# Embedding gather landing area: two alternating halves by tile parity, with matching changes to the gather loop and the transposes

A Trainium2 kernel in raw Bass, reviewed for correctness before it was run.

## The reference

~~~python
import numpy as np
import jax
import jax.numpy as jnp
def _softmax(x, axis=-1):
    return jax.nn.softmax(x, axis=axis)
def _gelu(x):
    return jax.nn.gelu(x, approximate=True)
def _silu(x):
    return jax.nn.silu(x)
def _sigmoid(x):
    return jax.nn.sigmoid(x)
def _layernorm(x, axis=-1, eps=1e-05):
    m = jnp.mean(x, axis=axis, keepdims=True)
    v = jnp.var(x, axis=axis, keepdims=True)
    return (x - m) / jnp.sqrt(v + eps)
def _scatter_add(tgt, idx, src, axis=0):
    return tgt.at[idx].add(src)
def _segment_sum(src, seg, n):
    return jax.ops.segment_sum(src, seg, n)
kernel_name = 'mk_dlrm_tower_d1_rec_r8_3b22b2'
def setup_inputs(seed: int=0):
    np.random.seed(seed)
    _w = jnp.asarray
    def _rec_inputs():
        import jax
        import jax.numpy as jnp
        _tk = jax.random.key(seed)
        dense_ctx = jax.random.normal(jax.random.fold_in(_tk, 190), (2048, 16), jnp.float32)
        ids = jnp.stack([jax.random.randint(jax.random.fold_in(_tk, 200 + f), (2048,), 0, v, jnp.int32) for f, v in enumerate([1000, 12500, 1250, 125000, 12500, 1000, 1000, 12500, 1250, 12500, 1250, 12500, 12500, 12500, 1250, 1000, 12500, 12500, 1000, 1000, 1000, 1000, 1000, 1000, 1000, 1000, 1000])], axis=1)
        tbl_0 = 0.05 * jax.random.normal(jax.random.fold_in(_tk, 500 + 0), (1000, 128), jnp.float32)
        tbl_1 = 0.05 * jax.random.normal(jax.random.fold_in(_tk, 500 + 1), (12500, 128), jnp.float32)
        tbl_2 = 0.05 * jax.random.normal(jax.random.fold_in(_tk, 500 + 2), (1250, 128), jnp.float32)
        tbl_3 = 0.05 * jax.random.normal(jax.random.fold_in(_tk, 500 + 3), (125000, 128), jnp.float32)
        tbl_4 = 0.05 * jax.random.normal(jax.random.fold_in(_tk, 500 + 4), (12500, 128), jnp.float32)
        tbl_5 = 0.05 * jax.random.normal(jax.random.fold_in(_tk, 500 + 5), (1000, 128), jnp.float32)
        tbl_6 = 0.05 * jax.random.normal(jax.random.fold_in(_tk, 500 + 6), (1000, 128), jnp.float32)
        tbl_7 = 0.05 * jax.random.normal(jax.random.fold_in(_tk, 500 + 7), (12500, 128), jnp.float32)
        tbl_8 = 0.05 * jax.random.normal(jax.random.fold_in(_tk, 500 + 8), (1250, 128), jnp.float32)
        tbl_9 = 0.05 * jax.random.normal(jax.random.fold_in(_tk, 500 + 9), (12500, 128), jnp.float32)
        tbl_10 = 0.05 * jax.random.normal(jax.random.fold_in(_tk, 500 + 10), (1250, 128), jnp.float32)
        tbl_11 = 0.05 * jax.random.normal(jax.random.fold_in(_tk, 500 + 11), (12500, 128), jnp.float32)
        tbl_12 = 0.05 * jax.random.normal(jax.random.fold_in(_tk, 500 + 12), (12500, 128), jnp.float32)
        tbl_13 = 0.05 * jax.random.normal(jax.random.fold_in(_tk, 500 + 13), (12500, 128), jnp.float32)
        tbl_14 = 0.05 * jax.random.normal(jax.random.fold_in(_tk, 500 + 14), (1250, 128), jnp.float32)
        tbl_15 = 0.05 * jax.random.normal(jax.random.fold_in(_tk, 500 + 15), (1000, 128), jnp.float32)
        tbl_16 = 0.05 * jax.random.normal(jax.random.fold_in(_tk, 500 + 16), (12500, 128), jnp.float32)
        tbl_17 = 0.05 * jax.random.normal(jax.random.fold_in(_tk, 500 + 17), (12500, 128), jnp.float32)
        tbl_18 = 0.05 * jax.random.normal(jax.random.fold_in(_tk, 500 + 18), (1000, 128), jnp.float32)
        tbl_19 = 0.05 * jax.random.normal(jax.random.fold_in(_tk, 500 + 19), (1000, 128), jnp.float32)
        tbl_20 = 0.05 * jax.random.normal(jax.random.fold_in(_tk, 500 + 20), (1000, 128), jnp.float32)
        tbl_21 = 0.05 * jax.random.normal(jax.random.fold_in(_tk, 500 + 21), (1000, 128), jnp.float32)
        tbl_22 = 0.05 * jax.random.normal(jax.random.fold_in(_tk, 500 + 22), (1000, 128), jnp.float32)
        tbl_23 = 0.05 * jax.random.normal(jax.random.fold_in(_tk, 500 + 23), (1000, 128), jnp.float32)
        tbl_24 = 0.05 * jax.random.normal(jax.random.fold_in(_tk, 500 + 24), (1000, 128), jnp.float32)
        tbl_25 = 0.05 * jax.random.normal(jax.random.fold_in(_tk, 500 + 25), (1000, 128), jnp.float32)
        tbl_26 = 0.05 * jax.random.normal(jax.random.fold_in(_tk, 500 + 26), (1000, 128), jnp.float32)
        _rk = jax.random.fold_in(_tk, 7)
        W_top1 = 0.0161733 * jax.random.normal(jax.random.fold_in(_tk, 801), (3823, 512), jnp.float32)
        W_top2 = 0.0441942 * jax.random.normal(jax.random.fold_in(_tk, 802), (512, 256), jnp.float32)
        W_top3 = 0.0625 * jax.random.normal(jax.random.fold_in(_tk, 803), (256, 1), jnp.float32)
        b_top1 = jnp.zeros((512,), jnp.float32)
        b_top2 = jnp.zeros((256,), jnp.float32)
        return (dense_ctx, ids, tbl_0, tbl_1, tbl_2, tbl_3, tbl_4, tbl_5, tbl_6, tbl_7, tbl_8, tbl_9, tbl_10, tbl_11, tbl_12, tbl_13, tbl_14, tbl_15, tbl_16, tbl_17, tbl_18, tbl_19, tbl_20, tbl_21, tbl_22, tbl_23, tbl_24, tbl_25, tbl_26, W_top1, b_top1, W_top2, b_top2, W_top3)
    dense_ctx, ids, tbl_0, tbl_1, tbl_2, tbl_3, tbl_4, tbl_5, tbl_6, tbl_7, tbl_8, tbl_9, tbl_10, tbl_11, tbl_12, tbl_13, tbl_14, tbl_15, tbl_16, tbl_17, tbl_18, tbl_19, tbl_20, tbl_21, tbl_22, tbl_23, tbl_24, tbl_25, tbl_26, W_top1, b_top1, W_top2, b_top2, W_top3 = _rec_inputs()
    def _L0_rec_setup():
        import jax, jax.numpy as jnp
        import numpy as np
        NUM_FEATURES = 27
        FEATURE_DIM = 128
        BATCH = 2048
        _TRIU_I, _TRIU_J = np.triu_indices(NUM_FEATURES, k=1)
        key = jax.random.key(seed)
        embeddings = jax.random.normal(key, (BATCH, NUM_FEATURES, FEATURE_DIM), dtype=jnp.float32)
        return {'embeddings': embeddings}
    _L0_rec_all = _L0_rec_setup()
    _L0_rec_in = {k: v for k, v in _L0_rec_all.items() if k in ()}
    del _L0_rec_all
    return {'dense_ctx': dense_ctx, 'ids': ids, 'tbl_0': tbl_0, 'tbl_1': tbl_1, 'tbl_2': tbl_2, 'tbl_3': tbl_3, 'tbl_4': tbl_4, 'tbl_5': tbl_5, 'tbl_6': tbl_6, 'tbl_7': tbl_7, 'tbl_8': tbl_8, 'tbl_9': tbl_9, 'tbl_10': tbl_10, 'tbl_11': tbl_11, 'tbl_12': tbl_12, 'tbl_13': tbl_13, 'tbl_14': tbl_14, 'tbl_15': tbl_15, 'tbl_16': tbl_16, 'tbl_17': tbl_17, 'tbl_18': tbl_18, 'tbl_19': tbl_19, 'tbl_20': tbl_20, 'tbl_21': tbl_21, 'tbl_22': tbl_22, 'tbl_23': tbl_23, 'tbl_24': tbl_24, 'tbl_25': tbl_25, 'tbl_26': tbl_26, 'W_top1': W_top1, 'b_top1': b_top1, 'W_top2': W_top2, 'b_top2': b_top2, 'W_top3': W_top3}
def reference(dense_ctx, ids, tbl_0, tbl_1, tbl_2, tbl_3, tbl_4, tbl_5, tbl_6, tbl_7, tbl_8, tbl_9, tbl_10, tbl_11, tbl_12, tbl_13, tbl_14, tbl_15, tbl_16, tbl_17, tbl_18, tbl_19, tbl_20, tbl_21, tbl_22, tbl_23, tbl_24, tbl_25, tbl_26, W_top1, b_top1, W_top2, b_top2, W_top3):
    import jax
    import jax.numpy as jnp
    def _L0_rec_ref(embeddings):
        import jax, jax.numpy as jnp
        import numpy as np
        NUM_FEATURES = 27
        FEATURE_DIM = 128
        BATCH = 2048
        _TRIU_I, _TRIU_J = np.triu_indices(NUM_FEATURES, k=1)
        B = embeddings.shape[0]
        interactions = jnp.einsum('bfd,bgd->bfg', embeddings, embeddings)
        flat_interactions = interactions[:, _TRIU_I, _TRIU_J]
        flat_embeddings = embeddings.reshape(B, -1)
        return jnp.concatenate([flat_embeddings, flat_interactions], axis=1)
    e = jnp.stack([tbl_0[ids[:, 0]], tbl_1[ids[:, 1]], tbl_2[ids[:, 2]], tbl_3[ids[:, 3]], tbl_4[ids[:, 4]], tbl_5[ids[:, 5]], tbl_6[ids[:, 6]], tbl_7[ids[:, 7]], tbl_8[ids[:, 8]], tbl_9[ids[:, 9]], tbl_10[ids[:, 10]], tbl_11[ids[:, 11]], tbl_12[ids[:, 12]], tbl_13[ids[:, 13]], tbl_14[ids[:, 14]], tbl_15[ids[:, 15]], tbl_16[ids[:, 16]], tbl_17[ids[:, 17]], tbl_18[ids[:, 18]], tbl_19[ids[:, 19]], tbl_20[ids[:, 20]], tbl_21[ids[:, 21]], tbl_22[ids[:, 22]], tbl_23[ids[:, 23]], tbl_24[ids[:, 24]], tbl_25[ids[:, 25]], tbl_26[ids[:, 26]]], axis=1)
    z = _L0_rec_ref(e)
    z = z.reshape(z.shape[0], -1)
    h = jnp.concatenate([z, dense_ctx], axis=1)
    h = jnp.maximum(h @ W_top1 + b_top1, 0.0)
    h = jnp.maximum(h @ W_top2 + b_top2, 0.0)
    y = h @ W_top3
    return y
_drawn_inputs = setup_inputs
def setup_inputs(seed=0):
    import zlib
    import numpy as np
    out = dict(_drawn_inputs(seed))
    spreads = {'b_top1': (0.0, 0.1), 'b_top2': (0.0, 0.1)}
    factors = {}
    for name, (base, spread) in spreads.items():
        noise = np.random.default_rng([zlib.crc32(name.encode()), seed]).standard_normal(out[name].shape)
        drawn = base * np.exp(spread * noise) if base else spread * noise
        out[name] = jnp.asarray(drawn.astype(out[name].dtype))
    for name, factor in factors.items():
        out[name] = (out[name] * factor).astype(out[name].dtype)
    return out
~~~

## The kernel before

This version passed the check below.

~~~python
import concourse.bass as bass
from concourse import mybir
from contextlib import ExitStack
def dlrm_tower_kernel(nc, dense_ctx, ids, tables, w_top1, b_top1, w_top2, b_top2, w_top3, out):
    fp32 = mybir.dt.float32
    fp32r = mybir.dt.float32r
    i32 = mybir.dt.int32
    ALU = mybir.AluOpType
    ACT = mybir.ActivationFunctionType
    P = 128
    BATCH, NF = ids.shape
    D = tables[0].shape[1]
    NCTX = dense_ctx.shape[1]
    K1, H1 = w_top1.shape
    H2 = w_top2.shape[1]
    TILES = BATCH // P
    NPAIR = NF * (NF - 1) // 2
    NCOL = NPAIR + NCTX + 1
    assert D == P and K1 == NF * D + NCOL - 1 and H1 == 512 and BATCH % P == 0
    GF = 4
    GROUPS = [list(range(f, min(f + GF, NF))) for f in range(0, NF, GF)]
    NG = len(GROUPS)
    COL_CHUNKS = [(c, min(P, NCOL - c)) for c in range(0, NCOL, P)]
    NCC = len(COL_CHUNKS)
    FULL = NCOL // P
    REST = NCOL - FULL * P
    K2 = H1 // P
    PER = H1 // H2
    STAGES = 6
    Q = 32
    NJ = P // Q
    GE = NF + 1
    XW = 2 * GE
    QB = 2
    UNITS = Q // QB
    BANKS = 3
    ctx = ExitStack()
    with ctx:
        def sb(name, shape, dt=fp32):
            return ctx.enter_context(nc.sbuf_tensor(name, shape, dt))
        def ps(name, shape):
            return ctx.enter_context(nc.psum_tensor(name, shape, fp32))
        def sem(name):
            return ctx.enter_context(nc.semaphore(name))
        w_hi = sb("w_hi", [P, NF, H1], fp32r)
        w_lo = sb("w_lo", [P, NF, H1], fp32r)
        w_cols = sb("w_cols", [P, NCC, H1])
        w_2 = sb("w_2", [P, K2, H2])
        emb_x = sb("emb_x", [P, 2, P, Q], fp32r)
        emb = sb("emb", [P, NF * D])
        g_buf = sb("g_buf", [P, 2 * Q * XW])
        gram = sb("gram", [P, NF, NF])
        cols = sb("cols", [P, NCOL])
        ctx_rows = sb("ctx_rows", [P, TILES, NCTX])
        cols_t = sb("cols_t", [P, NCC * P])
        h1 = sb("h1", [P, H1])
        h1_t = sb("h1_t", [P, H1])
        h2 = sb("h2", [P, H2])
        b2_rows = sb("b2_rows", [P, H2])
        w3_rows = sb("w3_rows", [P, H2])
        ident = sb("ident", [P, P])
        idx = sb("idx", [P, TILES, NF], i32)
        y = sb("y", [P, TILES])
        g_raw = g_buf[:, 0:Q * XW].rearrange("p (q n) -> p q n", n=XW)
        g_turned = g_buf[:, Q * XW:2 * Q * XW].rearrange("p (n f) -> p n f", f=Q)
        stage = g_buf[:, 0:STAGES * H1].rearrange("p (s n) -> p s n", s=STAGES)
        ps_t = ps("ps_t", [P, 2, GF * P])
        ps_acc = ps("ps_acc", [P, 2, H1])
        ps_gram = ps("ps_gram", [P, BANKS, 512])
        ps_late = ps("ps_late", [P, 512])
        s_ids = sem("s_ids")
        s_ctx = sem("s_ctx")
        s_const = sem("s_const")
        s_w_raw = [sem(f"s_w_raw{s}") for s in range(STAGES)]
        s_w_late = sem("s_w_late")
        s_gather = [sem(f"s_gather{g}") for g in range(NG)]
        s_zero = sem("s_zero")
        s_ident = sem("s_ident")
        s_pads = sem("s_pads")
        s_ones = sem("s_ones")
        s_w_hi = sem("s_w_hi")
        s_w_lo = sem("s_w_lo")
        s_pe_t = sem("s_pe_t")
        s_emb_hi = sem("s_emb_hi")
        s_emb_lo = sem("s_emb_lo")
        s_emb_mm = sem("s_emb_mm")
        s_gram = sem("s_gram")
        s_act_raw = sem("s_act_raw")
        s_dve_raw = sem("s_dve_raw")
        s_turned = sem("s_turned")
        s_sum = sem("s_sum")
        s_cols = sem("s_cols")
        s_cols_t = sem("s_cols_t")
        s_cols_out = sem("s_cols_out")
        s_acc = sem("s_acc")
        s_h1 = sem("s_h1")
        s_h1_t = sem("s_h1_t")
        s_h1_out = sem("s_h1_out")
        s_l2 = sem("s_l2")
        s_h2 = sem("s_h2")
        s_y = sem("s_y")
        s_stored = sem("s_stored")
        def emb_part(part, f):
            return emb_x[:, part, :, f]
        def group_part(part, g):
            return emb_x[:, part, :, GROUPS[g][0]:GROUPS[g][-1] + 1]
        def turned_bank(n, g):
            return ps_t[:, n % 2, 0:GF * P].rearrange("p (b f) -> p b f", f=GF)[:, :, 0:len(GROUPS[g])]
        def gram_weights(q):
            return emb_x[:, 0, NJ * q:NJ * (q + 1), :].rearrange("p j f -> p (j f)")
        def gram_stream(q):
            return emb_x[:, :, NJ * q:NJ * (q + 1), 0:GE].rearrange("p x j f -> p j x f")
        def raw_blocks(t, j, k):
            rows = slice(j * Q, (j + 1) * Q)
            bank = (UNITS * t + k) % BANKS
            source = ps_gram[rows, bank, 0:QB * NJ * XW].rearrange("p (q n) -> p q n", q=QB)
            return g_raw[rows, k * QB:(k + 1) * QB, :], source[:, :, j * XW:(j + 1) * XW]
        block = ctx.enter_context(nc.Block())
        @block.sync
        def _(sp):
            def load_weights(c):
                s = c % STAGES
                if c >= STAGES:
                    sp.wait_ge(s_w_lo, c - STAGES + 1)
                sp.dma_start(stage[:, s, :], w_top1[c * P:(c + 1) * P, :]).then_inc(s_w_raw[s], 16)
            sp.dma_start(idx[:, :, :].rearrange("p t f -> p (t f)"),
                         ids.rearrange("(p t) f -> p (t f)", t=TILES)).then_inc(s_ids, 16)
            for c in range(NF):
                load_weights(c)
            sp.dma_start(w_cols[:, 0:FULL, :], w_top1[NF * D:(NF + FULL) * D, :].rearrange(
                "(c p) n -> p c n", p=P)).then_inc(s_w_late, 16)
            sp.dma_start(w_cols[0:REST - 1, FULL, :], w_top1[(NF + FULL) * D:K1, :]
                         ).then_inc(s_w_late, 16)
            sp.dma_start(w_cols[REST - 1:REST, FULL, :], b_top1.rearrange("(o n) -> o n", o=1)
                         ).then_inc(s_w_late, 16)
            sp.dma_start(w_2[:, :, :], w_top2.rearrange("(k p) n -> p k n", p=P)
                         ).then_inc(s_w_late, 16)
            rows = dense_ctx.rearrange("(q j t) c -> j q (t c)", j=NJ, t=TILES)
            for j in range(NJ):
                sp.dma_start(ctx_rows[j * Q:(j + 1) * Q, :, :].rearrange("p t c -> p (t c)"),
                             rows[j, :, :]).then_inc(s_ctx, 16)
            sp.wait_ge(s_y, TILES)
            sp.dma_start(out.rearrange("(p t) o -> p (t o)", t=TILES),
                         y[:, :]).then_inc(s_stored, 16)
            sp.wait_ge(s_stored, 16)
        @block.gpsimd
        def _(pool):
            pool.memset(ident[:, :], 0.0).then_inc(s_zero, 1)
            pool.wait_ge(s_zero, 1)
            pool.affine_select(out=ident[:, :], in_=ident[:, :], compare_op=ALU.not_equal, fill=1.0,
                               base=0, pattern=[[-1, P]], channel_multiplier=1).then_inc(s_ident, 1)
            pool.wait_ge(s_ids, 16)
            for t in range(TILES):
                for g in range(NG):
                    if t > 0:
                        pool.wait_ge(s_pe_t, NG * (t - 1) + g + 1)
                    for f in GROUPS[g]:
                        pool.indirect_dma_start(
                            out=emb[:, f * D:(f + 1) * D], out_offset=None, in_=tables[f],
                            in_offset=bass.IndirectOffsetOnAxis(ap=idx[:, t, f:f + 1], axis=0)
                        ).then_inc(s_gather[g], 16)
        @block.tensor
        def _(pe):
            def turn_group(t, g):
                n = NG * t + g
                pe.wait_ge(s_gather[g], (t + 1) * 16 * len(GROUPS[g]))
                if n >= 2:
                    pe.wait_ge(s_emb_lo, n - 1)
                for i, f in enumerate(GROUPS[g]):
                    last = pe.transpose(turned_bank(n, g)[:, :, i], emb[:, f * D:(f + 1) * D],
                                        ident[:, :])
                last.then_inc(s_pe_t, 1)
            def multiply(t, f):
                g = f // GF
                if f == 0 and t >= 2:
                    pe.wait_ge(s_h1, t - 1)
                if f == GROUPS[g][0]:
                    pe.wait_ge(s_emb_lo, NG * t + g + 1)
                    if t == 0:
                        pe.wait_ge(s_w_lo, GROUPS[g][-1] + 1)
                acc = ps_acc[:, t % 2, :]
                pe.matmul(acc, emb_part(0, f), w_hi[:, f, :], start=(f == 0), stop=False)
                pe.matmul(acc, emb_part(0, f), w_lo[:, f, :], start=False, stop=False)
                last = pe.matmul(acc, emb_part(1, f), w_hi[:, f, :], start=False, stop=False)
                if f == GROUPS[g][-1]:
                    last.then_inc(s_emb_mm, 1)
            def multiply_group(t, g):
                for f in GROUPS[g]:
                    multiply(t, f)
            def gram_unit(t, k):
                if k == 0:
                    pe.wait_ge(s_emb_lo, NG * t + NG)
                    if t == 0:
                        pe.wait_ge(s_pads, 1)
                n = UNITS * t + k
                if n >= BANKS:
                    m = n - BANKS
                    if m % 2 == 0:
                        pe.wait_ge(s_act_raw, m // 2 + 1)
                    else:
                        pe.wait_ge(s_dve_raw, m // 2 + 1)
                for i in range(QB):
                    q = k * QB + i
                    last = pe.matmul(
                        ps_gram[:, n % BANKS, i * NJ * XW:(i + 1) * NJ * XW],
                        gram_weights(q), gram_stream(q), start=True, stop=True)
                last.then_inc(s_gram, 1)
            def turn_columns(t):
                pe.wait_ge(s_cols, t + 1)
                if t > 0:
                    pe.wait_ge(s_h2, t)
                if t == 0:
                    pe.wait_ge(s_ones, 1)
                for n, (c, k) in enumerate(COL_CHUNKS):
                    turned = ps_late[0:k, n * P:(n + 1) * P].rearrange("p (q j) -> p j q", j=NJ)
                    last = pe.transpose(turned, cols[:, c:c + k], ident[:, :])
                last.then_inc(s_cols_t, 1)
            def multiply_columns(t):
                pe.wait_ge(s_cols_out, t + 1)
                if t == 0:
                    pe.wait_ge(s_w_late, 64)
                for n, (c, k) in enumerate(COL_CHUNKS):
                    last = pe.matmul(ps_acc[:, t % 2, :], cols_t[0:k, n * P:(n + 1) * P],
                                     w_cols[0:k, n, :], start=False, stop=(n == NCC - 1))
                last.then_inc(s_acc, 1)
            def turn_h1(t):
                pe.wait_ge(s_h1, t + 1)
                for k in range(K2):
                    last = pe.transpose(ps_late[:, k * P:(k + 1) * P], h1[:, k * P:(k + 1) * P],
                                        ident[:, :])
                last.then_inc(s_h1_t, 1)
            def layer_2(t):
                pe.wait_ge(s_h1_out, t + 1)
                for k in range(K2):
                    last = pe.matmul(ps_late[:, 0:H2], h1_t[:, k * P:(k + 1) * P], w_2[:, k, :],
                                     start=(k == 0), stop=(k == K2 - 1))
                last.then_inc(s_l2, 1)
            BEFORE_UNIT = [2, 1, 1, 0, 1, 1, 0, 1, 1, 0, 1, 1, 0, 1, 0, 0]
            assert len(BEFORE_UNIT) == UNITS and sum(BEFORE_UNIT) == NF - 4 * GF
            pe.wait_ge(s_ident, 1)
            turn_group(0, 0)
            turn_group(0, 1)
            for t in range(TILES):
                multiply_group(t, 0)
                turn_group(t, 2)
                multiply_group(t, 1)
                turn_group(t, 3)
                multiply_group(t, 2)
                if t > 0:
                    turn_columns(t - 1)
                turn_group(t, 4)
                if t > 0:
                    multiply_columns(t - 1)
                multiply_group(t, 3)
                turn_group(t, 5)
                if t > 0:
                    turn_h1(t - 1)
                turn_group(t, 6)
                f = 4 * GF
                for k in range(UNITS):
                    for _ in range(BEFORE_UNIT[k]):
                        multiply(t, f)
                        f += 1
                    gram_unit(t, k)
                    if t + 1 < TILES and k in (8, 12):
                        turn_group(t + 1, (k - 8) // 4)
                if t > 0:
                    layer_2(t - 1)
            t = TILES - 1
            turn_columns(t)
            multiply_columns(t)
            turn_h1(t)
            layer_2(t)
        @block.scalar
        def _(act):
            def split_weights(c):
                act.wait_ge(s_w_raw[c % STAGES], 16 * (c // STAGES + 1))
                act.activation(w_hi[:, c, :], stage[:, c % STAGES, :],
                               ACT.Copy).then_inc(s_w_hi, 1)
            def split_group(t, g):
                n = NG * t + g
                act.wait_ge(s_pe_t, n + 1)
                if t > 0:
                    act.wait_ge(s_emb_mm, n - NG + 1)
                    act.wait_ge(s_gram, UNITS * t)
                act.activation(group_part(0, g), turned_bank(n, g),
                               ACT.Copy).then_inc(s_emb_hi, 1)
            def take_columns(t):
                act.wait_ge(s_cols_t, t + 1)
                if t > 0:
                    act.wait_ge(s_acc, t)
                act.activation(cols_t[:, 0:FULL * P], ps_late[:, 0:FULL * P], ACT.Copy)
                act.activation(cols_t[0:REST, FULL * P:NCC * P], ps_late[0:REST, FULL * P:NCC * P],
                               ACT.Copy).then_inc(s_cols_out, 1)
            def relu_h1(t):
                act.wait_ge(s_acc, t + 1)
                if t > 0:
                    act.wait_ge(s_h1_t, t)
                act.activation(h1[:, :], ps_acc[:, t % 2, :], ACT.Relu).then_inc(s_h1, 1)
            def take_h1(t):
                act.wait_ge(s_h1_t, t + 1)
                if t > 0:
                    act.wait_ge(s_l2, t)
                act.activation(h1_t[:, :], ps_late[:, :], ACT.Copy).then_inc(s_h1_out, 1)
            def take_blocks(t, k):
                act.wait_ge(s_gram, UNITS * t + k + 1)
                if k == 0:
                    if t == 0:
                        act.wait_ge(s_w_lo, NF)
                    else:
                        act.wait_ge(s_turned, t)
                for j in range(NJ):
                    target, source = raw_blocks(t, j, k)
                    last = act.activation(target, source, ACT.Copy)
                last.then_inc(s_act_raw, 1)
            act.dma_start(b2_rows[:, :], b_top2.partition_broadcast(P)).then_inc(s_const, 16)
            act.dma_start(w3_rows[:, :],
                          w_top3.rearrange("k o -> (k o)").partition_broadcast(P)
                          ).then_inc(s_const, 16)
            for t in range(TILES):
                for g in range(NG):
                    if t == 0:
                        for c in GROUPS[g]:
                            split_weights(c)
                    split_group(t, g)
                    if t > 0 and g == 3:
                        take_columns(t - 1)
                    if t > 0 and g == 4:
                        relu_h1(t - 1)
                    if t > 0 and g == 5:
                        take_h1(t - 1)
                for k in range(0, UNITS, 2):
                    take_blocks(t, k)
            take_columns(TILES - 1)
            relu_h1(TILES - 1)
            take_h1(TILES - 1)
        @block.vector
        def _(dve):
            def split_weights(c):
                dve.wait_ge(s_w_hi, c + 1)
                dve.tensor_tensor(w_lo[:, c, :], stage[:, c % STAGES, :],
                                  w_hi[:, c, :].bitcast(fp32),
                                  ALU.subtract).then_inc(s_w_lo, 1)
            def split_group(t, g):
                n = NG * t + g
                dve.wait_ge(s_emb_hi, n + 1)
                dve.tensor_tensor(group_part(1, g), turned_bank(n, g),
                                  group_part(0, g).bitcast(fp32),
                                  ALU.subtract).then_inc(s_emb_lo, 1)
            def take_blocks(t, k):
                dve.wait_ge(s_gram, UNITS * t + k + 1)
                if t == 0 and k == 1:
                    dve.wait_ge(s_w_lo, NF)
                for j in range(NJ):
                    target, source = raw_blocks(t, j, k)
                    last = dve.tensor_copy(target, source)
                last.then_inc(s_dve_raw, 1)
            def turn_blocks(t):
                dve.wait_ge(s_act_raw, UNITS // 2 * (t + 1))
                dve.wait_ge(s_dve_raw, UNITS // 2 * (t + 1))
                dve.transpose(g_turned.rearrange("p n f -> p (n f)"),
                              g_raw.rearrange("p q n -> p n q")).then_inc(s_turned, 1)
            def add_parts(t):
                dve.wait_ge(s_turned, t + 1)
                dve.tensor_tensor(gram[:, :, :], g_turned[:, 0:NF, 0:NF],
                                  g_turned[:, GE:GE + NF, 0:NF], ALU.add).then_inc(s_sum, 1)
            def pack_pairs(t, f_from, f_to):
                if f_from == 0:
                    dve.wait_ge(s_sum, t + 1)
                    if t == 0:
                        dve.wait_ge(s_ctx, 16 * NJ)
                    else:
                        dve.wait_ge(s_cols_t, t)
                    dve.tensor_copy(cols[:, NPAIR:NPAIR + NCTX], ctx_rows[:, t, :])
                for f in range(f_from, f_to):
                    c = f * (NF - 1) - f * (f - 1) // 2
                    last = dve.tensor_tensor(cols[:, c:c + NF - 1 - f], gram[:, f + 1:NF, f],
                                             g_turned[:, GE + f, f + 1:NF], ALU.add)
                if f_to == NF - 1:
                    last.then_inc(s_cols, 1)
            def layer_3(t):
                if t == 0:
                    dve.wait_ge(s_const, 32)
                dve.wait_ge(s_l2, t + 1)
                dve.tensor_tensor(h2[:, :], ps_late[:, 0:H2], b2_rows[:, :],
                                  ALU.add).then_inc(s_h2, 1)
                dve.wait_ge(s_h2, t + 1)
                dve.scalar_tensor_tensor(out=h2[:, :], in0=h2[:, :], scalar=0.0,
                                         in1=w3_rows[:, :], op0=ALU.max, op1=ALU.mult,
                                         accum_out=y[:, t:t + 1]).then_inc(s_y, 1)
            dve.memset(emb_x[:, :, :, NF:Q].bitcast(fp32), 0.0).then_inc(s_pads, 1)
            dve.memset(cols[:, NCOL - 1:NCOL], 1.0).then_inc(s_ones, 1)
            for t in range(TILES):
                for g in range(NG):
                    if t == 0:
                        for c in GROUPS[g]:
                            split_weights(c)
                    split_group(t, g)
                    if t > 0:
                        if g == 0:
                            turn_blocks(t - 1)
                        if g == 1:
                            add_parts(t - 1)
                            pack_pairs(t - 1, 0, 10)
                        if g == 2:
                            pack_pairs(t - 1, 10, NF - 1)
                            if t > 1:
                                layer_3(t - 2)
                for k in range(1, UNITS, 2):
                    take_blocks(t, k)
            t = TILES - 1
            turn_blocks(t)
            add_parts(t)
            layer_3(t - 1)
            pack_pairs(t, 0, NF - 1)
            layer_3(t)
N_TABLES = 27
_INS = (["dense_ctx", "ids"] + [f"tbl_{i}" for i in range(N_TABLES)]
        + ["W_top1", "b_top1", "W_top2", "b_top2", "W_top3"])
def kernel(**inputs):
    import numpy as np
    import concourse.bacc as bacc
    from concourse.bass_utils import run_bass_kernel_spmd
    nc = bacc.Bacc("TRN2", target_bir_lowering=False, num_devices=1)
    arrays, aps = {}, {}
    for name in _INS:
        a = np.ascontiguousarray(inputs[name])
        arrays[f"in_{name}"] = a
        aps[name] = nc.dram_tensor(f"in_{name}", a.shape, mybir.dt.from_np(a.dtype),
                                   kind="ExternalInput").ap()
    batch = inputs["ids"].shape[0]
    out = nc.dram_tensor("out", (batch, 1), mybir.dt.float32, kind="ExternalOutput").ap()
    dlrm_tower_kernel(nc, aps["dense_ctx"], aps["ids"], [aps[f"tbl_{i}"] for i in range(N_TABLES)],
                      aps["W_top1"], aps["b_top1"], aps["W_top2"], aps["b_top2"], aps["W_top3"], out)
    r = run_bass_kernel_spmd(nc, [arrays], core_ids=[0])
    return r.results[0]["out"]
~~~

## The change

The raw gathered embedding rows in `emb` get a second copy, picked by `t % 2`, so GpSimd can fetch the rows of the next tile while TensorE still transposes those of the current one. The gather loop now waits for the transposes of tile `t - 2` rather than `t - 1`, because that is the last tile that used the same half. TensorE reads the half that belongs to its tile. The aim is to hide the latency of the 27 indirect gathers per tile; the arithmetic is untouched.

~~~diff
--- before.py
+++ after.py
@@ -46,9 +46,9 @@
         w_lo = sb("w_lo", [P, NF, H1], fp32r)
         w_cols = sb("w_cols", [P, NCC, H1])
         w_2 = sb("w_2", [P, K2, H2])
         emb_x = sb("emb_x", [P, 2, P, Q], fp32r)
-        emb = sb("emb", [P, NF * D])
+        emb = sb("emb", [P, 2, NF * D])
         g_buf = sb("g_buf", [P, 2 * Q * XW])
         gram = sb("gram", [P, NF, NF])
         cols = sb("cols", [P, NCOL])
         ctx_rows = sb("ctx_rows", [P, TILES, NCTX])
@@ -151,13 +151,13 @@
                                base=0, pattern=[[-1, P]], channel_multiplier=1).then_inc(s_ident, 1)
             pool.wait_ge(s_ids, 16)
             for t in range(TILES):
                 for g in range(NG):
-                    if t > 0:
-                        pool.wait_ge(s_pe_t, NG * (t - 1) + g + 1)
+                    if t > 1:
+                        pool.wait_ge(s_pe_t, NG * (t - 2) + g + 1)
                     for f in GROUPS[g]:
                         pool.indirect_dma_start(
-                            out=emb[:, f * D:(f + 1) * D], out_offset=None, in_=tables[f],
+                            out=emb[:, t % 2, f * D:(f + 1) * D], out_offset=None, in_=tables[f],
                             in_offset=bass.IndirectOffsetOnAxis(ap=idx[:, t, f:f + 1], axis=0)
                         ).then_inc(s_gather[g], 16)
         @block.tensor
         def _(pe):
@@ -166,9 +166,9 @@
                 pe.wait_ge(s_gather[g], (t + 1) * 16 * len(GROUPS[g]))
                 if n >= 2:
                     pe.wait_ge(s_emb_lo, n - 1)
                 for i, f in enumerate(GROUPS[g]):
-                    last = pe.transpose(turned_bank(n, g)[:, :, i], emb[:, f * D:(f + 1) * D],
+                    last = pe.transpose(turned_bank(n, g)[:, :, i], emb[:, t % 2, f * D:(f + 1) * D],
                                         ident[:, :])
                 last.then_inc(s_pe_t, 1)
             def multiply(t, f):
                 g = f // GF
~~~

## The check

The check is the build for the chip, then a run in the instruction-level simulator with its race detector on. The run must end, and the outputs must be finite and agree with the reference within bounds. The ways it can end:

A. it passes
B. a data race: two accesses to the same memory (SBUF, PSUM or DRAM) that nothing orders, a PSUM bank conflict among them
C. a semaphore race: a wait that different increments can meet, or an increment or clear that is not ordered with a wait and can change what the wait sees
D. deadlock or hang: instructions wait on each other for ever, whether the build finds the cycle, the simulator stops, or the run times out
E. NaN or inf turns up in an output or on the way
F. wrong values: finite, but they differ from the reference by more than the check allows
G. a read of memory that was never written or still holds another tile's data, or an access out of bounds
H. the build refuses the kernel: no space, an operand or instruction that the hardware rules do not allow, or a check of the builder such as low-precision accumulation
I. the chip stops the program with an error

## The review, before the run

**Space.** `emb` grows from 13824 to 27648 bytes per partition. The largest entries:
- `w_hi` and `w_lo`: 110592 together
- `emb_x`: 32768
- `emb`: 27648
- `g_buf`: 14336
- `w_cols`: 6144
- `w_2`: 4096

With the small tensors the total is about 212004 bytes. The Trainium skill's SBUF page leaves about 208 KiB, or 212992 bytes, after the descriptor scratch. It fits with under 1 KiB to spare. PSUM is unchanged.

**Shapes and layout.** `emb[:, t % 2, f * D:(f + 1) * D]` is still 128 partitions by 128 contiguous fp32 values. The gather and the transpose use the same parity and slice, so no unwritten bytes are named. Safe.

**Reuse of a half (write after read).** Gathers for tile t overwrite what the transposes of tile t-2 read. `pool.wait_ge(s_pe_t, NG * (t - 2) + g + 1)` covers this. `turn_group` runs with n = 7t+g strictly ascending, including the early `turn_group(t + 1, (k - 8) // 4)`, and each call increments once. For t=2, g=0 the wait is 1, which is group (0,0). Safe.

**Deadlock.** The new pool wait is weaker than the old one and no other wait changes. Safe.

**Downstream.** `s_emb_hi`, `s_emb_lo`, `s_emb_mm`, `s_gram`, the `ps_t` parity and the `emb_x` reuse do not depend on `emb`. They are as in the passing version. Numerics are unchanged.

**Gather completion (read after write).** This deserves the least trust. TensorE waits with `pe.wait_ge(s_gather[g], (t + 1) * 16 * len(GROUPS[g]))`. There is one semaphore per group, shared by all tiles and both halves.

Before the change, gathers of (t+1, g) were issued only after `s_pe_t` showed that group (t, g) was transposed. PE had by then passed its wait on `s_gather[g]`. So only one tile's gathers could be in flight on each semaphore, and the threshold meant that all of them had landed.

Now the guard is `if t > 1`. For t=0 and t=1 the pool issues all 54 gathers with no wait between them. Take group 0:
- Tile 0 contributes 4 × 16 = 64, and PE waits for 64 before `turn_group(0, 0)`.
- Tile 1 contributes another 64 to the same `s_gather[0]`, and nothing orders those increments after PE's wait.
- A count of 64 can be, for example, 60 from tile 0 and 4 from tile 1. PE then transposes rows in half 0 that have not landed.

It continues in steady state. Gathers of (t, g) need only (t-2, g) transposed, so they overlap those of (t-1, g). The wait for `t * 16 * len` can be met by increments of tile t.

Issue from one GpSimd queue does not repair this. The Trainium skill's DMA page says a DMA runs on up to 16 engines that finish independently. It describes two DMAs in flight on one semaphore letting a wait pass early, and asks for one semaphore per in-flight slot.

The 23 gathers between the two uses of a four-feature group's semaphore make a bad value unlikely in a timed run, but they order nothing. The file already follows the rule elsewhere: `s_w_raw` has one semaphore per stage. `s_w_late`, `s_ctx` and `s_const` are waited on only at their full totals.

A race detector should object to a wait that increments of either tile can satisfy. It might report the unordered gather write and transpose read instead. If the simulator treats the software queue as strictly in order, the run passes. The fix is an `s_gather` per group and parity, with waits of `(t // 2 + 1) * 16 * len(GROUPS[g])`.

Chances: A 13%, B 7%, C 74%, D 1%, E 0.5%, F 1%, G 1%, H 2%, I 0.5%.

Forecast: C

## The result

The version failed with a semaphore race.

~~~text
SemaphoreRace: Pool (I-203) increments semaphore 110:s_gather0 from 64 to 80 and is not ordered after PE (I-1518)'s wait for it >= 64, which can be met by Pool (I-122) (incremented it to 16), Pool (I-125) (incremented it to 32), Pool (I-128) (incremented it to 48), Pool (I-131) (incremented it to 64) and also by Pool (I-125) (incremented it to 32), Pool (I-128) (incremented it to 48), Pool (I-131) (incremented it to 64) and this update: on hardware the wait may pass after either.
~~~

## The repair

A later version passed the same check. Against the failing version:

~~~diff
--- before.py
+++ after.py
@@ -73,7 +73,7 @@
         s_const = sem("s_const")
         s_w_raw = [sem(f"s_w_raw{s}") for s in range(STAGES)]
         s_w_late = sem("s_w_late")
-        s_gather = [sem(f"s_gather{g}") for g in range(NG)]
+        s_gather = [[sem(f"s_gather{b}_{g}") for g in range(NG)] for b in range(2)]
         s_zero = sem("s_zero")
         s_ident = sem("s_ident")
         s_pads = sem("s_pads")
@@ -158,12 +158,12 @@
                         pool.indirect_dma_start(
                             out=emb[:, t % 2, f * D:(f + 1) * D], out_offset=None, in_=tables[f],
                             in_offset=bass.IndirectOffsetOnAxis(ap=idx[:, t, f:f + 1], axis=0)
-                        ).then_inc(s_gather[g], 16)
+                        ).then_inc(s_gather[t % 2][g], 16)
         @block.tensor
         def _(pe):
             def turn_group(t, g):
                 n = NG * t + g
-                pe.wait_ge(s_gather[g], (t + 1) * 16 * len(GROUPS[g]))
+                pe.wait_ge(s_gather[t % 2][g], (t // 2 + 1) * 16 * len(GROUPS[g]))
                 if n >= 2:
                     pe.wait_ge(s_emb_lo, n - 1)
                 for i, f in enumerate(GROUPS[g]):
~~~

## Why

**The lines.** The change lets two tiles of gathers be outstanding at once:

`if t > 1:`
`pool.wait_ge(s_pe_t, NG * (t - 2) + g + 1)`

The completion semaphores stayed one per group, shared by all tiles:

`s_gather = [sem(f"s_gather{g}") for g in range(NG)]`
`pe.wait_ge(s_gather[g], (t + 1) * 16 * len(GROUPS[g]))`

The data buffer was doubled and its semaphore was not.

**The arithmetic.** Group 0 holds four features, so each tile adds 4 × 16 = 64 to `s_gather0`. The wait `>= 64` in the message is `turn_group(0, 0)`, since (0 + 1) × 16 × 4 = 64.

The message lists I-122, I-125, I-128 and I-131 as the first four increments. They are tile 0's gathers of features 0 to 3. The fifth increment, I-203, takes the count from 64 to 80, so it is tile 1's gather of feature 0. The numbering agrees: the listed gathers are 3 apart, and 27 gathers later is 122 + 81 = 203.

For t = 1 the condition `t > 1` is false. Pool therefore waits for nothing from PE before issuing I-203. The checker's second set is I-125, I-128, I-131 and I-203, again 64. In that order of events PE passes its wait while I-122, tile 0's gather of feature 0, has not completed. It then transposes a part of half 0 that may not have arrived.

**Why the earlier version passed.** For t = 1, g = 0 the old wait was `s_pe_t >= 1`. PE raises that only after transposing group (0, 0), hence after its wait on `s_gather0`. Every tile 1 increment on that semaphore came after the wait. The semaphore depended on that order as much as the buffer did.

**The repair.** Three lines change, and all are needed:
- `s_gather = [[sem(f"s_gather{b}_{g}") for g in range(NG)] for b in range(2)]` makes one semaphore per half and group.
- `.then_inc(s_gather[t % 2][g], 16)` sends each gather's count to its own half's semaphore.
- `pe.wait_ge(s_gather[t % 2][g], (t // 2 + 1) * 16 * len(GROUPS[g]))` counts only the uses of that half. Over tiles 0, 2, 4 it asks 64, 128, 192 for a four-feature group. At tile 15 it asks 512, or 384 for the last group of three.

This cures the fault. The next gathers on the same semaphore belong to tile t + 2. Pool issues them after `s_pe_t >= NG * t + g + 1`, so after PE passed the wait for (t, g). Only one tile's gathers are outstanding per semaphore, and the threshold can be met only when all of them are complete.

The doubled `emb`, the slices with `t % 2` and the relaxed pool wait all remain in the passing version. The double buffer, its space and its write-after-read guard are therefore not at fault.

**Not settled.** The message names one wait and one unordered increment. By the same count the other groups had the same defect, and so had every tile but the last, whose threshold is the full total; these were not reported separately. No run shows a wrong value from it.

## On a chip

Harm is possible on a chip: the Trainium skill's DMA page says a DMA's up to 16 engines finish independently and that two DMAs in flight on one semaphore can satisfy a wait before the earlier has landed, with stale data observed on trn2 in a test program. Here PE could transpose missing or old embedding rows. How often is not shown; 23 other gathers lie between the two uses of `s_gather0`, which may make it rare, but nothing here measures that, and no hardware run of this kernel is shown.

## The review in hindsight

The review named the fault, the letter and the wait that the tool reported. The deciding step was to ask what the old pool wait had protected besides the buffer: "only one tile's gathers could be in flight on each semaphore". It then counted group 0 with real numbers, 64 from tile 0 and another 64 from tile 1 with "nothing orders those increments after PE's wait".

Its example of 60 plus 4 is finer than the tool's. The message swaps a whole gather, I-203 for I-122. Both describe the same missing order.

The review also kept the data guard apart from the count: the section on reuse of a half is right, and the repair leaves that wait untouched. The fix it proposed, a semaphore per group and parity with waits of `(t // 2 + 1) * 16 * len(GROUPS[g])`, is the one that passed. No real flaw is visible in it.

## What to carry to other kernels

When a buffer gains a second slot and the producer's wait is relaxed to match, look at the completion semaphore as well: the old wait may also have kept the next round's increments behind the consumer's wait. For each threshold, list every increment that can be issued before that wait has passed, and require that only one set of them reaches the value. For DMAs waited on slot by slot rather than at their full total, that means one semaphore per in-flight slot, with the wait counting uses of that slot. A single issuing queue did not count as order here: every increment in the report came from Pool.
